# A change to a kernel

A Trainium2 kernel in raw Bass. Each change is traced through the code before it is run; then its result is given, and at the end why.

## The inputs

From the reference program:

~~~python
kernel_name = 'mk_macaron_d1_jaxref_r8_c8e553'
~~~

The reference program's inputs, by name, type and shape:

~~~text
L0_attn_x: float32 [4, 1024, 128]
L0_attn_W_disp: float32 [128, 256]
L0_attn_W_val: float32 [128, 128]
L0_attn_rel_pos_emb: float32 [64, 16]
L0_attn_W_strain: float32 [16, 16]
L0_attn_W_pos: float32 [16, 16]
L0_attn_W_bond: float32 [16, 1]
L0_attn_W_dmg: float32 [16, 16]
L0_attn_b_dmg: float32 [16]
L0_attn_W_dmg_out: float32 [16, 1]
L0_attn_b_dmg_out: float32 [1]
L0_attn_W_cproj: float32 [128, 128]
L0_ffn_rms_w: float32 [128]
L0_ffn_gate_w: float32 [8, 128]
L0_ffn_W1: float32 [8, 128, 512]
L0_ffn_b1: float32 [8, 512]
L0_ffn_W2: float32 [8, 512, 128]
L0_ffn_b2: float32 [8, 128]
~~~

## The kernel

This version passes the check below. Parts that the changes do not touch are left out, as marked.

~~~python
import concourse.bass as bass
from concourse import mybir
from contextlib import ExitStack
def prog(nc, x, W_disp, W_val, rel_pos_emb, W_strain, W_pos, W_bond, W_dmg, b_dmg, W_dmg_out,
         b_dmg_out, W_cproj, rms_w, gate_w, W1, b1, W2, b2, out):
    fp32 = mybir.dt.float32
    i32 = mybir.dt.int32
    u32 = mybir.dt.uint32
    ALU = mybir.AluOpType
    ACT = mybir.ActivationFunctionType
    AX = mybir.AxisListType
    B, T, D = x.shape
    HORIZON, BD = rel_pos_emb.shape
    H = W_disp.shape[1] // BD
    HS = D // H
    P = 128
    TILES = B * T // P
    TB = T // P
    HH = P // BD
    HALVES = H // HH
    BANK = 512
    NB = T // BANK
    OFFS = 16
    GROUPS = HORIZON // OFFS
    PAD = 16
    LTW = GROUPS * T + HORIZON
    KEYS = 64
    BANDW = KEYS + HORIZON
    LN_EPS = 1e-5
    RMS_EPS = 1e-6
    E, _, FF = W1.shape
    FC = FF // P
    UNROLL = 8
    EARLY = TILES - TB
    FIRST = (0, 0, EARLY)
    COUNT = (TILES, EARLY, TB)
# ... lines 37 to 46 stand in the diff
    ctx = ExitStack()
    with ctx:
        def sb(name, shape, dt=fp32):
# ... lines 50 to 52 left out
        def sem(name):
            return ctx.enter_context(nc.semaphore(name))
        def window(first, dims):
            return bass.AP(tensor=first.tensor, offset=first.offset, ap=[first.ap[0]] + dims)
        X = sb("X", [P, TILES, D])
        YT = sb("YT", [P, B * T])
        A = [sb(f"A{i}", [P, 4, T]) for i in range(4)]
# ... lines 60 to 63 left out
        LTF = [sb("LT0", [P, LTW]), sb("LT1", [P, LTW])]
        LT = [lt[:, 0:GROUPS * T].rearrange("p (g t) -> p g t", g=GROUPS) for lt in LTF]
        R = sb("R", [P, 4 * T + 4 * HH * HORIZON + 2 * 2 * HH * BANDW])
# ... lines 67 to 72 left out
        WT = [R[:, GROUPS * T + i * HH * HORIZON:GROUPS * T + (i + 1) * HH * HORIZON].rearrange(
# ... lines 74 to 78 left out
        LTS_BW = [R[:, i * 2 * HH * BANDW:(i + 1) * 2 * HH * BANDW].rearrange("p (i c) -> p i c", i=2)
# ... lines 80 to 88 left out
        UID = LTF[0][:, 0:TILES * (D + 1)].rearrange("p (n d) -> p n d", d=D + 1)
        U = UID[:, :, 0:D]
        YG = LTF[1][:, 0:TILES * D].rearrange("p (n d) -> p n d", d=D)
# ... lines 92 to 96 left out
        GTAT = (0, 0, 6 * TILES * E)
        GT = [[AF[5][:, GTAT[g] + i * COUNT[g] * E:GTAT[g] + (i + 1) * COUNT[g] * E].rearrange(
            "p (n e) -> p n e", e=E) for i in range(8)] for g in range(3)]
        XS = [AF[4][:, i * (D + 1):(i + 1) * (D + 1)] for i in range(UNROLL)]
# ... lines 101 to 106 left out
        YB = [AF[6][:, (2 + i) * D:(3 + i) * D] for i in range(4)]
        STAT = AF[4][:, 1040:1040 + 6 * TILES].rearrange("p (k n) -> p k n", k=6)
        POS = AF[4][:, 1232:1264].bitcast(u32)
        SCORE = AF[4][:, 1264:1296]
        SMALL = AF[4][:, 1296:1344].rearrange("p (k e) -> p k e", k=6)
        CNTI = AF[4][:, 1344:1352].bitcast(i32)
# ... lines 113 to 120 stand in the diff
        TRI = AF[4][:, 1664:1664 + P]
        COLS = sb("COLS", [P, E + 1 + E * FC])
        B1C = COLS[:, E + 1:E + 1 + E * FC]
        GATEW = sb("GATEW", [P, E])
        IT = sb("IT", [P, 4], i32)
# ... lines 126 to 159 left out
        MX = [pb("MX0", BANK), pb("MX1", BANK)]
        XT = [[MX[k][:, 0:P] for k in range(2)], [ACC[0][:, k * BANK:k * BANK + P] for k in range(2)]]
        DOWN = [ACC[1][:, k * BANK:k * BANK + D] for k in range(2)]
        LOGITS = [CT[:, 0:TILES * E], CT[:, 0:EARLY * E], MX[0][:, 0:TB * E]]
        RANKS = [MX[1][:, 0:2 * TILES * E], CT[:, BANK:BANK + 2 * EARLY * E], MX[1][:, 0:2 * TB * E]]
        xs_d = nc.dram_tensor("sorted_tokens", (SORTED[1] * P, D + 1), fp32, kind="Internal").ap()
        ys_d = nc.dram_tensor("expert_outputs", (B * T + UNROLL * P, D), fp32, kind="Internal").ap()
        flat_d = nc.dram_tensor("exponentials", (P, LTW), fp32, kind="Internal").ap()
        band_d = nc.dram_tensor("band", (TB, P, HH * BANDW), fp32, kind="Internal").ap()
        x_loaded = [sem(f"x_loaded{b}") for b in range(B)]
# ... lines 170 to 175 left out
        yt_ready = sem("yt_ready")
        norm_parts = sem("norm_parts")
        norm_moments = sem("norm_moments")
# ... lines 179 to 184 stand in the diff
        gate_logits = sem("gate_logits")
        gate_exp = sem("gate_exp")
        route_steps = sem("route_steps")
# ... lines 188 to 193 left out
        scattered = sem("scattered")
# ... lines 195 to 197 left out
        y_loaded = [sem(f"y_loaded{i}") for i in range(B)]
        x_arrived = [sem(f"x_arrived{i}") for i in range(UNROLL)]
        y_stored = [sem(f"y_stored{i}") for i in range(4)]
# ... lines 201 to 208 left out
        ffn_added = sem("ffn_added")
# ... lines 210 to 223 left out
        b_used = sem("b_used")
# ... lines 225 to 233 left out
        flat_written = sem("flat_written")
        skewed = sem("skewed")
        v_done = sem("v_done")
        v_ready = sem("v_ready")
        den_done = sem("den_done")
        recip_done = sem("recip_done")
        lts_turned = sem("lts_turned")
        wt_ready = sem("wt_ready")
        band_written = [sem(f"band_written{i}") for i in range(4)]
        bw_loaded = [sem(f"bw_loaded{i}") for i in range(2)]
        strips_done = sem("strips_done")
        num_done = sem("num_done")
        o_ready = sem("o_ready")
        cproj_done = sem("cproj_done")
        x_added = sem("x_added")
        out_stored = sem("out_stored")
        def known(u):
            return isinstance(u, int)
# ... lines 252 to 255 left out
        def columns(m, half):
            return slice(max(lag(m), half * BANK), (half + 1) * BANK)
        def later(sem_name, engine, ph, i, c, back):
            if ph > 0 or not isinstance(i, int) or UNROLL * i + c - back >= 0:
                engine.wait_ge(sem_name, ph * SORTED[0] + UNROLL * i + c - back + 1)
        def slots(engine, slot):
            for i in (0, None, LOOPS):
                held = {}
                if i is None:
                    with engine.Fori(1, LOOPS) as i:
                        for c in range(1, UNROLL + 1):
                            slot(i, c, held)
                else:
                    for c in range(1 if i else -2, UNROLL + 1):
                        slot(i, c, held)
        def inside(ph, i, c):
            return not isinstance(i, int) or 0 <= UNROLL * i + c < SORTED[ph]
        def expert_of(engine, ph, i, t, held):
# ... lines 274 to 290 stand in the diff
                        queue.wait_ge(band_written[blk % 4], 32 * (2 * v + blk // 4 + 1))
                    if v == UNITS - 1 and n >= 2:
                        queue.wait_ge(lts_turned, TB * UNITS)
                    elif 4 * v + n - 1 > 0:
                        queue.wait_ge(num_done, 4 * v + n - 1)
                    if v == 0 and n == 0:
# ... lines 297 to 302 stand in the diff
        def _(sp):
            for b in range(B):
                sp.dma_start(X[:, b * TB:(b + 1) * TB, :],
                             x[b].rearrange("(n p) d -> p n d", p=P)).then_inc(x_loaded[b], 16)
                if b == 0:
                    sp.dma_start(ROWS[0:E, :], gate_w).then_inc(rows_loaded, 16)
                    sp.dma_start(ROWS[E:E + 1, :], rms_w.unsqueeze(0)).then_inc(rows_loaded, 16)
# ... lines 310 to 312 left out
            def clear_sorted():
                sp.dma_start(xs_d.rearrange("(g p n) d -> p g (n d)", p=P, n=UNROLL),
                             SPARE.unsqueeze(1).broadcast_to([P, SORTED[1] // UNROLL, UNROLL * (D + 1)])
                             ).then_inc(xs_cleared, 16)
            def load_experts(ph):
                sp.dma_start(W1F[ph].rearrange("p (e f) -> p e f", e=E), W1.rearrange("e d f -> d e f")
                             ).then_inc(ffn_loaded, 16)
                w2 = W2F[ph].rearrange("p (e c d) -> p e c d", e=E, c=FC)
                for e in range(E):
                    sp.dma_start(w2[:, e, :, :], W2[e].rearrange("(c f) d -> f c d", c=FC)).then_inc(ffn_loaded, 16)
# ... lines 323 to 329 left out
            for h in range(HH):
                rows = slice(h * BD, (h + 1) * BD)
# ... lines 332 to 335 left out
                sp.dma_start(BDMG[rows, :], b_dmg.unsqueeze(1)).then_inc(w_loaded, 16)
# ... lines 337 to 340 left out
            sp.wait_ge(dve_const, 4)
            for hh in range(HALVES):
                for h in range(HH):
# ... lines 344 to 368 stand in the diff
                         ).then_inc(band_cleared, 16)
            def skew(v, hh):
                sp.wait_ge(exp_done, v + 1)
                if v > 0:
                    sp.wait_ge(lts_turned, TB * v)
                sp.dma_start(flat_d, LTF[hh][:, :]).then_inc(flat_written, 16)
                sp.wait_ge(flat_written, 16 * (v + 1))
                skewed_rows = bass.AP(tensor=flat_d.tensor, offset=0,
# ... lines 377 to 383 stand in the diff
                skew(v, v % 2)
# ... lines 385 to 396 stand in the diff
                    for b in range(B - 1):
                        if b == 0:
                            for k in range(4):
                                sp.wait_ge(y_stored[k], 16 * (SORTED[0] + EARLY + E) // 4)
# ... lines 401 to 409 stand in the diff
                sp.wait_ge(y_stored[k], 16 * ((SORTED[0] + SORTED[1]) // 4))
            load_outputs(1, B - 1)
            store(B - 1)
            sp.wait_ge(out_stored, 16 * B)
        @block.gpsimd
        def _(pool):
            pool.memset(SPARE, 0.0).then_inc(spare_cleared, 1)
            pool.iota(IT[:, 0:1], [[0, 1]], base=0, channel_multiplier=1).then_inc(pool_const, 1)
            pool.iota(COLI, [[1, 128]], base=0, channel_multiplier=0).then_inc(pool_const, 1)
            pool.iota(COLSI, [[1, 4], [4, 2], [0, 16]], base=0, channel_multiplier=0).then_inc(pool_const, 1)
            pool.iota(COLBI, [[1, 8], [0, 16]], base=0, channel_multiplier=0).then_inc(pool_const, 1)
            pool.iota(CMI, [[1, HORIZON + 48]], base=-48, channel_multiplier=0).then_inc(pool_const, 1)
            pool.wait_ge(spare_cleared, 1)
            pool.iota(SPAREN[:, :, D:D + 1].bitcast(i32), [[P, UNROLL]], base=B * T, channel_multiplier=1
                      ).then_inc(spare_ready, 1)
            def scatter(g):
                if g < 2:
                    pool.wait_ge(norm_ready, 2 * B * g + 1)
                    pool.iota(UID[:, :, D:D + 1].bitcast(i32), [[P, TILES]], base=0, channel_multiplier=1
# ... lines 429 to 432 left out
                for n in range(FIRST[g], FIRST[g] + COUNT[g]):
                    pool.indirect_dma_start(
                        out=xs_d, out_offset=bass.IndirectOffsetOnAxis(POS[:, n:n + 1], 0),
                        in_=UID[:, n, :], in_offset=None).then_inc(scattered, 16)
            def outputs(ph, first, last):
                for t in range(first, last):
                    pool.wait_ge(y_ready, SORTED[0] * ph + t + 1)
                    pool.indirect_dma_start(
                        out=ys_d, out_offset=bass.IndirectOffsetOnAxis(XS[t % UNROLL][:, D:D + 1].bitcast(u32), 0),
# ... lines 442 to 447 stand in the diff
                if not (known(u) and u == 0 and m < 2):
                    pool.wait_ge(d_used, QUADS * u + m - 1)
                lo = lag(m)
# ... lines 451 to 455 left out
                pool.tensor_tensor(DQ[m % 2][:, 0:n, lo:T], one, other, ALU.subtract).then_inc(diff_d, 1)
            for u in (0, 1):
                for m in range(QUADS):
                    difference(u, u, m)
            with pool.Fori(1, B) as b:
                for hh in range(HALVES):
                    for m in range(QUADS):
                        difference(2 * b + hh, hh, m)
            scatter(1)
            outputs(1, 0, SCATTER_LATE)
            scatter(2)
# ... lines 467 to 472 stand in the diff
                    act.wait_ge(gate_logits, B * ph + b - 1)
                if ph == 1 and b == B - 1:
                    for half in range(2):
                        last = act.activation(UT[1][b % 2][:, half * BANK:(half + 1) * BANK], MX[half][:, :], ACT.Copy)
                    last.then_inc(u_evacuated, 1)
                else:
                    act.activation(UT[ph][b % 2], ACC[b % 2][:, :], ACT.Copy).then_inc(u_evacuated, 1)
# ... lines 480 to 482 left out
            def expert(ph, i, c, held):
                if inside(ph, i, c + 2):
                    e = expert_of(act, ph, i, c + 2, held)
                    later(up_done, act, ph, i, c + 2, 2)
                    act.activation(W1C[ph][(c + 2) % 2], W1F[ph][:, bass.ds(e * FF, FF)], ACT.Copy).then_inc(w1_ready, 1)
                if inside(ph, i, c + 1):
# ... lines 489 to 496 stand in the diff
            act.wait_ge(ffn_loaded, 16 * (E + 2))
            slots(act, lambda i, c, held: expert(0, i, c, held))
            act.wait_ge(consts_ready, 1)
# ... lines 500 to 507 stand in the diff
            def gelu_damage(u, m):
                act.wait_ge(diff_d, QUADS * u + m + 1)
                quad = DQ[m % 2][:, 0:3 if m == 0 else 4, lag(m):T]
                act.activation(quad, quad, ACT.Gelu, bias=BDMG[:, :], scale=-1.0 if negated(m) else 1.0
                               ).then_inc(gelu_d, 1)
            def gelu_bond(u, m):
                act.wait_ge(diff_b, QUADS * u + m + 1)
                quad = BQ[m % 2][:, 0:3 if m == 0 else 4, lag(m):T]
                act.activation(quad, quad, ACT.Gelu).then_inc(gelu_b, 1)
            def damage(u, hh, jg):
                act.wait_ge(d_used, QUADS * u + 4 * jg + 4)
                if jg == 0 and not (known(u) and u < 2):
                    act.wait_ge(skewed, SKEWS * (u - 1))
                    act.wait_ge(den_done, 2 * (u - 1))
                act.activation(LT[hh][:, jg, :], SD[:, :], ACT.Tanh, bias=BOUTH[:, :], scale=0.5
                               ).then_inc(tanh_done, 1)
            def exponentials(v, hh):
                act.wait_ge(shifted, 2 * v + 2)
                act.activation(LT[hh][:, :, :], LT[hh][:, :, :], ACT.Exp).then_inc(exp_done, 1)
            def unit(u, hh, v):
                for m in range(QUADS):
# ... lines 529 to 532 left out
                    if m == 2 and v is not None:
                        exponentials(v, 1 - hh)
            unit(0, 0, None)
            unit(1, 1, 0)
# ... lines 537 to 554 stand in the diff
                    gate_exponentials(2)
        @block.vector
        def _(dve):
            dve.memset(WC[:, :, :], 0.0).then_inc(dve_const, 1)
            dve.memset(VF[:, :], 0.0).then_inc(dve_const, 1)
            dve.memset(LTF[0][:, TILES * (D + 1):LTW], 0.0).then_inc(dve_const, 1)
# ... lines 561 to 572 left out
            dve.tensor_copy(COLS[:, :], MX[0][:, 0:E + 1 + E * FC]).then_inc(weights_ready, 1)
# ... lines 574 to 576 left out
            def attention_constants():
# ... lines 578 to 593 left out
                for kind in range(2):
                    for k in range(4):
                        step(dve.tensor_scalar(WSEL[:, kind, k, :], COL[:, 0:32], -8.0 * k, ITF[:, 2:3],
                                               ALU.add, ALU.is_equal))
                        step(dve.tensor_scalar(WSEL[:, kind, k, :], WSEL[:, kind, k, :], WCOL[:, kind:kind + 1],
                                               None, ALU.mult))
                step(dve.tensor_scalar(COLB, COLB, ITF[:, 2:3], None, ALU.is_equal))
                for kind in range(2):
                    step(dve.tensor_tensor(BDW[:, kind, :].rearrange("p (h c) -> p h c", c=BD),
                                           COLB.rearrange("p (h c) -> p h c", c=BD),
                                           WREP[:, kind, :].unsqueeze(1).broadcast_to([P, HH, BD]), ALU.mult))
                dve.tensor_copy(WPOSR, WPOS.unsqueeze(1).broadcast_to([BD, HH, BD])).then_inc(consts_ready, 1)
                dve.wait_ge(pe_const, 2)
                dve.tensor_copy(RELT, MX[0][0:BD, 0:HORIZON]).then_inc(weights_ready, 1)
                dve.wait_ge(pe_const, 3)
                dve.tensor_copy(WDT.rearrange("p h c -> p (h c)"), MX[1][:, 0:HALVES * P]).then_inc(weights_ready, 1)
                dve.wait_ge(pe_const, 4)
# ... lines 611 to 646 stand in the diff
                routed[0] += 1
                dve.wait_ge(route_steps, routed[0])
            def spread(table, n):
                return table.unsqueeze(2).broadcast_to([P, n, E])
            def route_shift(g):
                n, cols = COUNT[g], slice(FIRST[g], FIRST[g] + COUNT[g])
# ... lines 653 to 657 left out
                rstep(dve.tensor_reduce(STAT[:, 0, cols], lg, AX.X, ALU.max))
                dve.tensor_tensor(GT[g][0], lg, spread(STAT[:, 0, cols], n), ALU.subtract).then_inc(gate_shifted, 1)
# ... lines 660 to 667 left out
            def route_score(g):
                cols, gt = slice(FIRST[g], FIRST[g] + COUNT[g]), GT[g]
                dve.wait_ge(gate_exp, g + 1)
                rstep(dve.tensor_reduce(STAT[:, 2, cols], gt[1], AX.X, ALU.add))
                rstep(dve.reciprocal(STAT[:, 3, cols], STAT[:, 2, cols]))
                rstep(dve.tensor_scalar(SCORE[:, cols], STAT[:, 3, cols], 0.5, None, ALU.mult))
# ... lines 674 to 696 left out
            def route_places(g, src, ends):
# ... lines 698 to 700 left out
                rstep(dve.tensor_scalar(SMALL[:, 5, :], SMALL[:, 4, :], float(P), float(ROWS0[g] * P),
                                        ALU.mult, ALU.add))
                rstep(dve.tensor_tensor(gt[7], gt[src], gt[4], ALU.subtract))
                rstep(dve.tensor_tensor(gt[7], gt[7], before, ALU.add))
                rstep(dve.tensor_tensor(gt[7], gt[7], SMALL[:, 5, :].unsqueeze(1).broadcast_to([P, n, E]), ALU.add))
                rstep(dve.tensor_tensor(gt[7], gt[7], gt[3], ALU.mult))
                rstep(dve.tensor_reduce(STAT[:, 0, cols], gt[7], AX.X, ALU.add))
                dve.tensor_copy(POS[:, cols], STAT[:, 0, cols]).then_inc(route_ready, 1)
            def route_experts(g, ends):
                k = COUNT[g] + E
                tiles = slice(ROWS0[g], ROWS0[g] + k)
                marks = MARKS[g].rearrange("p (k e) -> p k e", e=E)
                rstep(dve.tensor_tensor(marks, COL[:, 0:k].unsqueeze(2).broadcast_to([P, k, E]),
                                        ends.unsqueeze(1).broadcast_to([P, k, E]), ALU.is_ge))
                rstep(dve.tensor_reduce(EIDF[:, tiles], marks, AX.X, ALU.add))
                dve.tensor_scalar(EID[:, tiles], EIDF[:, tiles], float(E - 1), None, ALU.min).then_inc(eid_ready, 1)
# ... lines 717 to 728 stand in the diff
                    e = expert_of(dve, ph, i, c + 1, held)
                    later(up_done, dve, ph, i, c + 1, 0)
                    later(silu_done, dve, ph, i, c + 1, 2)
                    dve.tensor_tensor(HB[k].rearrange("p (f t) -> p f t", t=P),
                                      CT[:, k * BANK:(k + 1) * BANK].rearrange("p (f t) -> p f t", t=P),
                                      B1C[:, bass.ds(e * FC, FC)].unsqueeze(2).broadcast_to([P, FC, P]),
                                      ALU.add).then_inc(biased, 1)
                if inside(ph, i, c + 2):
# ... lines 737 to 739 left out
                    dve.tensor_scalar(XST[k], XT[ph][k], COLS[:, E:E + 1], None, ALU.mult).then_inc(xt_ready, 1)
                    if c < UNROLL or ph > 0:
                        expert_of(dve, ph, i, c + 2, held)
                if inside(ph, i, c):
                    k = c % 4
                    e = expert_of(dve, ph, i, c, held)
                    later(down_done, dve, ph, i, c, 0)
# ... lines 747 to 759 stand in the diff
                    dve.wait_ge(diff_d, QUADS * (u - 1))
                at = PAD + half * BANK
                bank = MX[half] if known(u) and u == 0 else MX[1]
                dve.tensor_copy(DNOW[hh][:, at - PAD + 2:at - PAD + 2 + BANK], bank[:, :])
                dve.tensor_copy(DPAD[hh][:, at:at + BANK], bank[:, :]).then_inc(dpad_ready, 1)
# ... lines 765 to 768 left out
            def difference(u, m):
                if not (known(u) and u == 0 and m < 2):
                    dve.wait_ge(b_used, QUADS * u + m - 1)
# ... lines 772 to 779 left out
            def logits(u, hh, jg):
                dve.wait_ge(tanh_done, 4 * u + jg + 1)
                dve.wait_ge(b_used, QUADS * u + 4 * jg + 4)
# ... lines 783 to 790 left out
            def out_rows(v, half):
# ... lines 792 to 794 left out
                dve.tensor_tensor(RD[:, cols], MX[half][:, :], RD[:, cols], ALU.mult).then_inc(o_ready, 1)
            def add_x(v, vb, half):
                dve.wait_ge(cproj_done, 2 * v + half + 1)
                first = vb * TB + half * TB // 2
# ... lines 799 to 801 left out
            def task(m, hh, v, vb, u=None, nxt=False):
                if v is not None:
                    if m == 0:
# ... lines 805 to 811 left out
                        dve.tensor_reduce(SPREAD, M8[:, :, :].unsqueeze(2).unsqueeze(4).broadcast_to(
                            [P, TB, OFFS, HH, 1]), AX.X, ALU.max).then_inc(max_done, 1)
# ... lines 814 to 821 left out
                    if m == 2:
                        dve.wait_ge(v_done, v + 1)
                        if known(v) and v == 0:
                            dve.wait_ge(band_cleared, 16)
                        vals = MX[0][:, :].rearrange("p (n r q e) -> p n r q e", n=TB, r=2, q=4)
# ... lines 827 to 831 left out
                if v is not None:
                    if m in (3, 4):
                        half = m - 3
                        dve.wait_ge(den_done, 2 * v + half + 1)
                        dve.reciprocal(RD[:, half * BANK:(half + 1) * BANK], MX[half][:, :]).then_inc(recip_done, 1)
# ... lines 837 to 845 stand in the diff
                    if m == 12:
                        add_x(v, vb, 0)
# ... lines 848 to 858 left out
            def unit(u, hh, v, vb, v2, vb2, nxt):
                copy_bond(u)
                difference(u, 0)
                if v2 is not None:
                    task(15, 1 - hh, v2, vb2)
                for m in range(1, QUADS):
                    if m % 4 == 1 and m > 1:
                        logits(u, hh, m // 4 - 1)
                    if m == 1 and v is not None:
# ... lines 868 to 898 stand in the diff
            dve.wait_ge(ffn_loaded, 2 * 16 * (E + 2))
            held = {}
            for c in range(-2, SORTED[1] + 1):
                expert(1, 0, c, held)
                for half in range(2):
                    if c == NUMERATORS[half] + 1:
                        out_rows(UNITS - 1, half)
                    if c == ADD_X[half]:
# ... lines 907 to 919 stand in the diff
                if c == ROUTE + 2:
# ... lines 921 to 930 stand in the diff
            pe.wait_ge(rows_loaded, 48)
            pe.transpose(MX[0][:, 0:E + 1 + E * FC], ROWS[:, :], IDENT[0:E + 1 + E * FC, 0:E + 1 + E * FC]).then_inc(pe_const, 1)
            pe.wait_ge(weights_ready, 2)
            def attention_constants():
                pe.wait_ge(consts_ready, 1)
                pe.wait_ge(w_loaded, WL)
                pe.transpose(MX[0][0:BD, 0:HORIZON], REL[:, :], IDENT[0:HORIZON, 0:HORIZON]).then_inc(pe_const, 1)
                for hh in range(HALVES):
                    last = pe.transpose(MX[1][:, hh * P:(hh + 1) * P], WDISP[:, hh * P:(hh + 1) * P], IDENT[:, :])
                last.then_inc(pe_const, 1)
                pe.wait_ge(weights_ready, 4)
                pe.matmul(MX[0][:, 0:HORIZON], WPOSR[:, :, :].rearrange("p h c -> p (h c)"), RELT[:, :],
# ... lines 943 to 950 left out
            def turn(r, b):
                pe.wait_ge(norm_ready, B * r + b + 1)
                for n in range(TB):
                    to = MX[n // 4][:, n % 4 * P:(n % 4 + 1) * P] if (r, b) == (2, B - 1) else \
                        ACC[b % 2][:, n * P:(n + 1) * P]
                    last = pe.transpose(to, U[:, b * TB + n, :], IDENT[:, :])
                last.then_inc(u_transposed, 1)
            def gate_matmuls(ph, b, g):
                pe.wait_ge(u_evacuated, B * ph + b + 1)
                for n in range(TB):
                    at = (b * TB + n - FIRST[g]) * E
                    last = pe.matmul(LOGITS[g][:, at:at + E], UT[ph][b % 2][:, n * P:(n + 1) * P], GATEW[:, :],
                                     start=True, stop=True)
                last.then_inc(gate_logits, 1)
            def gate(ph, b):
                if b >= 2:
                    pe.wait_ge(u_evacuated, B * ph + b - 1)
                turn(2 * ph, b)
                gate_matmuls(ph, b, ph)
# ... lines 970 to 975 left out
            def expert(ph, i, c, held):
# ... lines 977 to 985 left out
                if inside(ph, i, c + 2):
                    k = (c + 2) % 2
                    pe.wait_ge(x_arrived[(c + 2) % UNROLL],
                               16 * ((SORTED[0] // UNROLL) * ph + i + (c + 2) // UNROLL + 1))
                    later(xt_ready, pe, ph, i, c + 2, 2)
                    pe.transpose(XT[ph][k], XS[(c + 2) % UNROLL][:, 0:D], IDENT[:, :]).then_inc(x_turned, 1)
# ... lines 992 to 1017 left out
            def bond(u, b, hh):
                if not (known(u) and u == 0):
                    pe.wait_ge(diff_b, QUADS * u)
# ... lines 1021 to 1037 left out
            def reduce_damage(u, m):
                if m % 4 == 0 and not (known(u) and u == 0 and m == 0):
                    pe.wait_ge(tanh_done, 4 * u + m // 4)
                pe.wait_ge(gelu_d, QUADS * u + m + 1)
                reduce(m, 1, DQ[m % 2], SD).then_inc(d_used, 1)
            def reduce_bond(u, m):
                if m % 4 == 0 and not (known(u) and u == 0 and m == 0):
                    pe.wait_ge(logits_ready, 4 * u + m // 4)
                pe.wait_ge(gelu_b, QUADS * u + m + 1)
# ... lines 1047 to 1050 left out
                reduce(m, 0, BQ[m % 2], SB).then_inc(b_used, 1)
# ... lines 1052 to 1067 left out
            def values(v, vb, hh):
# ... lines 1069 to 1071 left out
                last.then_inc(v_done, 1)
# ... lines 1073 to 1082 left out
            def numerators(v, c):
                pe.wait_ge(bw_loaded[c % 2], 16 * (2 * v + c // 2 + 1))
                bands = LTS_BW[c - 2].rearrange("p i (h c) -> p i h c", h=HH) if v == UNITS - 1 and c >= 2 else \
                    BW[c % 2]
                def strip(i, z, r, q, bank, at, first, width, start):
                    blk = 2 * c + i
# ... lines 1089 to 1094 left out
                for n, z in enumerate((0, 1) if c % 2 == 0 else (1, 0)):
                    if n:
                        pe.wait_ge(strips_done, 4 * v + c + 1)
                    for i in range(2):
                        blk = 2 * c + i
# ... lines 1100 to 1118 left out
            def piece(m, hh, v, vb, u=None, nxt=None):
# ... lines 1120 to 1154 left out
                if 6 <= m <= 9 and some:
                    if m == 6:
                        pe.wait_ge(skewed, SKEWS * (v + 1))
                    for blk in (2 * (m - 6), 2 * (m - 6) + 1):
                        if blk >= 2:
                            pe.wait_ge(wt_ready, TB * v + blk - 1)
                        elif lead:
                            pe.wait_ge(max_part, 8 * u + blk + 1)
                        else:
                            pe.wait_ge(recip_done, 2 * v + blk + 1)
                        turn_skewed(v, blk)
                if m == 10 and lead:
                    if some:
                        pe.wait_ge(wt_ready, TB * v + TB)
# ... lines 1169 to 1172 left out
                if m == 11 and some:
                    if lead:
                        pe.wait_ge(max_part, 8 * u + 4)
                    else:
                        pe.wait_ge(wt_ready, TB * v + TB)
# ... lines 1178 to 1198 left out
            def unit(u, hh, v, vb, nxt):
                for m in range(QUADS):
                    if m == QUADS - 1 and nxt is not None:
                        bond(u + 1, nxt, 1 - hh)
                    reduce_damage(u, m)
                    piece(m, hh, v, vb, u, nxt)
                    reduce_bond(u, m)
            for half in range(2):
                damage_half(0, 0, 0, half)
            bond(0, 0, 0)
            pe.wait_ge(g0_ready, 2)
# ... lines 1210 to 1221 stand in the diff
            pe.wait_ge(ffn_loaded, 2 * 16 * (E + 2))
            held = {}
            for c in range(-2, SORTED[1] + 1):
                if c == EARLY + E:
                    pe.wait_ge(eid_ready, 3)
                expert(1, 0, c, held)
                for half in range(2):
                    if c == NUMERATORS[half]:
                        numerators(UNITS - 1, 2 * half)
                        numerators(UNITS - 1, 2 * half + 1)
                    if c == CPROJ[half]:
                        cproj(UNITS - 1, 1, half)
                if c == TURN:
                    turn(2, B - 1)
                if c == GATE:
# ... lines 1237 to 1259 left out
~~~

## The check

Each version is built for the chip and then run in the instruction-level simulator with its race detector on. The run must end, and the outputs must be finite and agree with the reference within bounds. A version can fail by a data race, a semaphore race, a deadlock, NaN or inf, wrong values, a read of memory that it has not written, or a refusal by the build. The simulator fills memory that was never written with NaN and refuses most reads of bytes that still belong to an earlier tile.

## Change 1, to the kernel above

~~~diff
--- before.py
+++ after.py
@@ -37,10 +37,11 @@
     SORTED = (TILES + E, TILES + 2 * E)
     ROWS0 = (0, 0, EARLY + E)
     LOOPS = SORTED[0] // UNROLL - 1
-    NUMERATORS, CPROJ = (6, 10), (8, 12)
-    ADD_X, TURN, GATE, SHIFT, RANK, ROUTE = (9, 13), 16, 17, 18, 20, 21
-    SCATTER_LATE = 27
-    ADD_EARLY = 43
+    NUMERATORS, CPROJ = (7, 11), (9, 13)
+    ADD_X, TURN, GATE, SHIFT, RANK, ROUTE = (10, 14), 17, 18, 19, 20, 21
+    SCATTER_LATE = 25
+    ADD_EARLY = 38
+    NORMS = (((0, 1), (2, 3)), ((0,), (1, 2, 3)), ((0, 1, 2), (3,)))
     UNITS = 2 * B
     QUADS = 16
     SKEWS = 16
@@ -113,8 +114,10 @@
         EIDF = AF[4][:, 1352:1400]
         EID = AF[4][:, 1400:1448].bitcast(i32)
         PARTS = AF[4][:, 1448:1496].rearrange("p (n k) -> p n k", k=6)
-        MOMENTS = AF[4][:, 1496:1512].rearrange("p (n k) -> p n k", k=2)
-        ARG, ROOT, STEP = (AF[4][:, 1512 + 8 * k:1520 + 8 * k] for k in range(3))
+        STEP = AF[4][:, 1448:1496]
+        ARG = AF[4][:, 1496:1528]
+        MOMENTS = AF[4][:, 1920:1984].rearrange("p (n k) -> p n k", k=2)
+        ROOT, BIAS = AF[4][:, 1984:2016], AF[4][:, 2016:2048]
         MARKS = [AF[2][:, 0:SORTED[0] * E], AF[5][:, GTAT[2]:GTAT[2] + (EARLY + E) * E],
                  AF[4][:, 1792:1792 + (TB + E) * E]]
         ONES = AF[4][:, 1536:1536 + P]
@@ -179,6 +182,8 @@
         norm_args = sem("norm_args")
         norm_roots = sem("norm_roots")
         norm_newton = sem("norm_newton")
+        norm_biased = sem("norm_biased")
+        late_added = sem("late_added")
         norm_ready = sem("norm_ready")
         u_transposed = sem("u_transposed")
         u_evacuated = sem("u_evacuated")
@@ -274,17 +279,22 @@
             if t not in held:
                 held[t] = engine.value_load(EID[0:1, bass.ds(UNROLL * i + t, 1)], min_val=0, max_val=E - 1)
             return held[t]
+        def norm_group(r, g):
+            return sum(len(groups) for groups in NORMS[0:r]) + g + 1
+        def wt_slot(v, n):
+            return YT[:, (n - 4) * BANK:(n - 3) * BANK].rearrange("p (h j) -> p h j", h=HH) \
+                if v == UNITS - 1 and n >= 4 else WT[n % 4]
         def band_slot(v, n):
             return LTS_BW[n - 2] if v == UNITS - 1 and n >= 2 else BWF[n % 2]
-        def bands(queue, v):
-            for op in ("w0", "w1", "w2", "w3", "r0", "w4", "w5", "r1", "w6", "w7", "r2", "r3"):
+        def bands(queue, v, ops=("w0", "w1", "w2", "w3", "r0", "w4", "w5", "r1", "w6", "w7", "r2", "r3")):
+            for op in ops:
                 n = int(op[1])
                 if op[0] == "w":
                     queue.wait_ge(wt_ready, TB * v + n + 1)
                     for z in range(P // KEYS):
                         to = bass.AP(tensor=band_d.tensor, offset=(n * P + z * KEYS) * HH * BANDW,
                                      ap=[[HH * BANDW + 1, KEYS], [BANDW, HH], [1, HORIZON]])
-                        queue.dma_start(to, WT[n % 4][z * KEYS:(z + 1) * KEYS, :, :]
+                        queue.dma_start(to, wt_slot(v, n)[z * KEYS:(z + 1) * KEYS, :, :]
                                      ).then_inc(band_written[n % 4], 16)
                 else:
                     for blk in (2 * n, 2 * n + 1):
@@ -297,6 +307,9 @@
                         queue.wait_ge(xs_cleared, 32)
                     queue.dma_start(band_slot(v, n), band_d[2 * n:2 * n + 2].rearrange("i s c -> s i c")
                                  ).then_inc(bw_loaded[n % 2], 16)
+        def load_tile(queue, ph, i, c):
+            queue.dma_start(XS[c], xs_d[bass.ds((UNROLL * i + c) * P, P), :] if ph == 0 else
+                            xs_d[(UNROLL * i + c) * P:(UNROLL * i + c + 1) * P, :]).then_inc(x_arrived[c], 16)
         block = ctx.enter_context(nc.Block())
         WL = 16 * (1 + 5 * HH + 4 + 2 * HH)
         @block.sync
@@ -344,25 +357,24 @@
                     row = 32 * (h % 4) + 16 * (h // 4)
                     first = (hh * HH + h) * HS
                     sp.dma_start(WC[row:row + HS, hh, :], W_cproj[first:first + HS, :]).then_inc(w_loaded, 16)
-            def load_tile(ph, i, c):
-                sp.dma_start(XS[c], xs_d[bass.ds((UNROLL * i + c) * P, P), :] if ph == 0 else
-                             xs_d[(UNROLL * i + c) * P:(UNROLL * i + c + 1) * P, :]).then_inc(x_arrived[c], 16)
             def load_outputs(ph, b):
                 sp.dma_start(YG[:, b * TB:(b + 1) * TB, :],
                              ys_d[b * T:(b + 1) * T, :].rearrange("(n p) d -> p n d", p=P)).then_inc(y_loaded[b], 16)
             def sorted_tiles():
                 sp.wait_ge(scattered, 16 * TILES)
                 for c in range(UNROLL):
-                    load_tile(0, 0, c)
+                    load_tile(sp, 0, 0, c)
                 with sp.Fori(0, LOOPS) as i:
                     for c in range(UNROLL):
                         sp.wait_ge(y_stored[c % 4], 16 * (2 * i + c // 4 + 1))
-                        load_tile(0, i + 1, c)
+                        load_tile(sp, 0, i + 1, c)
                 for k in range(4):
                     sp.wait_ge(y_stored[k], 16 * (SORTED[0] // 4))
                 for b in range(B):
                     load_outputs(0, b)
             sorted_tiles()
+            for b in range(B):
+                sp.wait_ge(y_loaded[b], 16)
             clear_sorted()
             sp.dma_start(band_d.rearrange("n s c -> s n c"),
                          VF[:, 0:HH * BANDW].unsqueeze(1).broadcast_to([P, TB, HH * BANDW])
@@ -377,7 +389,7 @@
                                       ap=[[HH * LTW + 1, OFFS], [LTW, HH], [T + OFFS, GROUPS], [1, T]])
                 sp.dma_start(LTS, skewed_rows).then_inc(skewed, 16)
             def store(b):
-                sp.wait_ge(ffn_added, B + b + 1)
+                sp.wait_ge(ffn_added, b + 2)
                 sp.dma_start(out[b].rearrange("(n p) d -> p n d", p=P),
                              X[:, b * TB:(b + 1) * TB, :]).then_inc(out_stored, 16)
             for v in range(UNITS - 1):
@@ -385,12 +397,15 @@
                 bands(sp, v)
             sp.wait_ge(d_used, QUADS * UNITS)
             load_experts(1)
-            skew(UNITS - 1, 1)
-            sp.wait_ge(v_done, UNITS)
             sp.wait_ge(diff_d, QUADS * UNITS)
             load_biases(1)
-            sp.wait_ge(scattered, 16 * (TILES + EARLY))
-            for n in range(SORTED[1]):
+            skew(UNITS - 1, 1)
+            bands(sp, UNITS - 1, ("w0", "w1", "w2", "w3", "w4", "w5", "w6", "w7", "r0", "r1"))
+            for n in range(UNROLL, SORTED[1]):
+                if n == UNROLL + 2:
+                    bands(sp, UNITS - 1, ("r2",))
+                if n == UNROLL + 4:
+                    bands(sp, UNITS - 1, ("r3",))
                 if n == EARLY + E:
                     sp.wait_ge(scattered, 16 * 2 * TILES)
                 if n == SORTED[1] - UNROLL:
@@ -401,9 +416,8 @@
                             sp.wait_ge(den_done, 2 * UNITS)
                             sp.wait_ge(flat_written, 16 * UNITS)
                         load_outputs(1, b)
-                if n >= UNROLL:
-                    sp.wait_ge(y_stored[n % 4], 16 * ((SORTED[0] + n - UNROLL) // 4 + 1))
-                load_tile(1, n // UNROLL, n % UNROLL)
+                sp.wait_ge(y_stored[n % 4], 16 * ((SORTED[0] + n - UNROLL) // 4 + 1))
+                load_tile(sp, 1, n // UNROLL, n % UNROLL)
             for b in range(B - 1):
                 store(b)
             for k in range(4):
@@ -442,6 +456,12 @@
                         in_=YB[t % 4], in_offset=None).then_inc(y_stored[t % 4], 16)
             scatter(0)
             outputs(0, 0, SORTED[0])
+            for b in range(1, B):
+                pool.wait_ge(y_loaded[b], 16)
+                for n in range(b * TB, (b + 1) * TB):
+                    last = pool.scalar_tensor_tensor(X[:, n, :], YG[:, n, :], SCORE[:, n:n + 1], X[:, n, :],
+                                                     ALU.mult, ALU.add)
+                last.then_inc(late_added, 1)
             def difference(u, hh, m):
                 if m == 0:
                     pool.wait_ge(dpad_ready, 2 * u + 2)
@@ -467,6 +487,12 @@
             outputs(1, SCATTER_LATE, SORTED[1])
         @block.scalar
         def _(act):
+            def apply_norm(r, b):
+                act.wait_ge(norm_biased, norm_group(r, [b in batches for batches in NORMS[r]].index(True)))
+                for n in range(b * TB, (b + 1) * TB):
+                    last = act.activation(U[:, n, :], X[:, n, :], ACT.Identity, bias=BIAS[:, n:n + 1],
+                                          scale=ROOT[:, n:n + 1])
+                last.then_inc(norm_ready, 1)
             def evacuate(ph, b):
                 act.wait_ge(u_transposed, 2 * B * ph + b + 1)
                 if b >= 2:
@@ -489,8 +515,11 @@
                     later(biased, act, ph, i, c + 1, 0)
                     later(down_done, act, ph, i, c + 1, 2)
                     act.activation(HS_[ph][(c + 1) % 2], HB[(c + 1) % 2], ACT.Silu).then_inc(silu_done, 1)
-            for b in range(B):
-                evacuate(0, b)
+            for batches in NORMS[0]:
+                for b in batches:
+                    apply_norm(0, b)
+                for b in batches:
+                    evacuate(0, b)
             gate_exponentials(0)
             act.wait_ge(eid_ready, 1)
             act.wait_ge(weights_ready, 6)
@@ -500,8 +529,11 @@
             def tokens(b):
                 act.wait_ge(u_transposed, B + b + 1)
                 act.activation(YT[:, b * T:(b + 1) * T], ACC[b % 2][:, :], ACT.Copy).then_inc(yt_ready, 1)
-            for b in range(B):
-                tokens(b)
+            for batches in NORMS[1]:
+                for b in batches:
+                    apply_norm(1, b)
+                for b in batches:
+                    tokens(b)
             act.wait_ge(weights_ready, 6)
             act.activation(G0[:, 0:1], BDMG[:, :], ACT.Gelu).then_inc(g0_ready, 1)
             act.activation(G0[:, 1:2], PCOL[:, HORIZON - 1:HORIZON], ACT.Gelu).then_inc(g0_ready, 1)
@@ -537,18 +569,24 @@
             with act.Fori(1, B) as b:
                 for hh in range(HALVES):
                     unit(2 * b + hh, hh, 2 * b + hh - 1)
-            exponentials(UNITS - 1, 1)
+            for b in range(B - 1):
+                apply_norm(2, b)
             for b in range(B - 1):
                 evacuate(1, b)
+            exponentials(UNITS - 1, 1)
             gate_exponentials(1)
-            bands(act, UNITS - 1)
             act.wait_ge(eid_ready, 2)
+            act.wait_ge(scattered, 16 * (TILES + EARLY))
+            for c in range(UNROLL):
+                load_tile(act, 1, 0, c)
             act.wait_ge(ffn_loaded, 2 * 16 * (E + 2))
             held = {}
             for c in range(-2, SORTED[1] + 1):
                 if c == EARLY + E - 2:
                     act.wait_ge(eid_ready, 3)
                 expert(1, 0, c, held)
+                if c == TURN - 1:
+                    apply_norm(2, B - 1)
                 if c == TURN:
                     evacuate(1, B - 1)
                 if c == SHIFT:
@@ -611,36 +649,39 @@
                 dve.tensor_copy(PCOL[:, :], MX[0][:, 0:HORIZON]).then_inc(weights_ready, 1)
                 dve.wait_ge(pe_const, 5)
                 dve.tensor_copy(F[:, :, :, :].rearrange("p h k c -> p (h k c)"), MX[1][:, :]).then_inc(weights_ready, 1)
-            def norm(r, b, rms):
+            def moments(r, b):
                 n = B * r + b + 1
                 for t in range(TB):
                     last = dve.bn_stats(PARTS[:, t, :], X[:, b * TB + t, :])
                 last.then_inc(norm_parts, 1)
                 dve.wait_ge(norm_parts, n)
                 for t in range(TB):
-                    last = dve.bn_aggr(MOMENTS[:, t, :], PARTS[:, t, :])
+                    last = dve.bn_aggr(MOMENTS[:, b * TB + t, :], PARTS[:, t, :])
                 last.then_inc(norm_moments, 1)
                 dve.wait_ge(norm_moments, n)
+            def roots(r, g, rms):
+                n = norm_group(r, g)
+                first, last = NORMS[r][g][0] * TB, (NORMS[r][g][-1] + 1) * TB
+                arg, root, bias = (x[:, first:last] for x in (ARG, ROOT, BIAS))
+                step_ = STEP[:, 0:last - first]
                 slope, base = (1.0 + RMS_EPS, RMS_EPS * LN_EPS) if rms else (1.0, LN_EPS)
-                dve.tensor_scalar(ARG, MOMENTS[:, :, 1], slope, base, ALU.mult, ALU.add).then_inc(norm_args, 1)
+                dve.tensor_scalar(arg, MOMENTS[:, first:last, 1], slope, base, ALU.mult, ALU.add).then_inc(norm_args, 1)
                 dve.wait_ge(norm_args, n)
-                bits = ROOT.bitcast(i32)
-                dve.tensor_scalar(bits, ARG.bitcast(i32), 1, None, ALU.logical_shift_right).then_inc(norm_roots, 1)
+                bits = root.bitcast(i32)
+                dve.tensor_scalar(bits, arg.bitcast(i32), 1, None, ALU.logical_shift_right).then_inc(norm_roots, 1)
                 dve.wait_ge(norm_roots, 2 * n - 1)
                 dve.tensor_scalar(bits, bits, -1.0, float(0x5f3759df), ALU.mult, ALU.add).then_inc(norm_roots, 1)
                 dve.wait_ge(norm_roots, 2 * n)
                 k = 9 * (n - 1)
                 for i in range(3):
-                    dve.tensor_tensor(STEP, ROOT, ROOT, ALU.mult).then_inc(norm_newton, 1)
+                    dve.tensor_tensor(step_, root, root, ALU.mult).then_inc(norm_newton, 1)
                     dve.wait_ge(norm_newton, k + 3 * i + 1)
-                    dve.scalar_tensor_tensor(STEP, STEP, -0.5, ARG, ALU.mult, ALU.mult).then_inc(norm_newton, 1)
+                    dve.scalar_tensor_tensor(step_, step_, -0.5, arg, ALU.mult, ALU.mult).then_inc(norm_newton, 1)
                     dve.wait_ge(norm_newton, k + 3 * i + 2)
-                    dve.scalar_tensor_tensor(ROOT, STEP, 1.5, ROOT, ALU.add, ALU.mult).then_inc(norm_newton, 1)
+                    dve.scalar_tensor_tensor(root, step_, 1.5, root, ALU.add, ALU.mult).then_inc(norm_newton, 1)
                     dve.wait_ge(norm_newton, k + 3 * i + 3)
-                for t in range(TB):
-                    last = dve.tensor_scalar(U[:, b * TB + t, :], X[:, b * TB + t, :], MOMENTS[:, t, 0:1],
-                                             ROOT[:, t:t + 1], ALU.subtract, ALU.mult)
-                last.then_inc(norm_ready, 1)
+                dve.scalar_tensor_tensor(bias, MOMENTS[:, first:last, 0], -1.0, root, ALU.mult, ALU.mult
+                                         ).then_inc(norm_biased, 1)
             routed = [0]
             def rstep(ins):
                 ins.then_inc(route_steps, 1)
@@ -717,12 +758,14 @@
                 dve.wait_ge(eid_ready, g + 1)
             def route(g):
                 route_shift(g)
+                if g == 1:
+                    task(2, 0, UNITS - 1, B - 1)
                 route_pick(g)
-                route_score(g)
                 src = route_sums(g)
                 ends = route_ends(g, src)
                 route_places(g, src, ends)
                 route_experts(g, ends)
+                route_score(g)
             def expert(ph, i, c, held):
                 if inside(ph, i, c + 1):
                     k = (c + 1) % 2
@@ -747,13 +790,14 @@
                     if ph > 0 or not isinstance(i, int) or UNROLL * i + c - 4 >= 0:
                         dve.wait_ge(y_stored[k], 16 * ((SORTED[0] // 4) * ph + 2 * i + c // 4))
                     dve.tensor_tensor(YB[k], DOWN[c % 2], B2S[ph][:, bass.ds(e * D, D)], ALU.add).then_inc(y_ready, 1)
-            def add_outputs(ph, b):
-                dve.wait_ge(y_loaded[b], 16 * (ph + 1))
-                for n in range(b * TB, (b + 1) * TB):
-                    last = dve.scalar_tensor_tensor(X[:, n, :], YG[:, n, :], SCORE[:, n:n + 1], X[:, n, :],
-                                                    ALU.mult, ALU.add)
-                last.then_inc(ffn_added, 1)
-                dve.wait_ge(ffn_added, B * ph + b + 1)
+            def add_outputs(ph, first, last):
+                for n in range(first, last):
+                    if n % TB == 0:
+                        dve.wait_ge(y_loaded[n // TB], 16 * (ph + 1))
+                    added = dve.scalar_tensor_tensor(X[:, n, :], YG[:, n, :], SCORE[:, n:n + 1], X[:, n, :],
+                                                     ALU.mult, ALU.add)
+                    if n % TB == TB - 1:
+                        added.then_inc(ffn_added, 1)
             def copy_damage(u, hh, half):
                 dve.wait_ge(damage_proj_done, 2 * u + half + 1)
                 if not (known(u) and u < 2):
@@ -837,9 +881,9 @@
                     if 6 <= m <= 9:
                         for blk in (2 * (m - 6), 2 * (m - 6) + 1):
                             dve.wait_ge(lts_turned, TB * v + blk + 1)
-                            if not (known(v) and v == 0 and blk < 4):
+                            if not (known(v) and (v == 0 and blk < 4 or v == UNITS - 1 and blk >= 4)):
                                 dve.wait_ge(band_written[blk % 4], 32 * (2 * v + blk // 4))
-                            dve.tensor_copy(WT[blk % 4], MX[blk % 2][:, :].rearrange("p (j h) -> p h j", h=HH)
+                            dve.tensor_copy(wt_slot(v, blk), MX[blk % 2][:, :].rearrange("p (j h) -> p h j", h=HH)
                                             ).then_inc(wt_ready, 1)
                     if m == 11:
                         out_rows(v, 0)
@@ -868,31 +912,38 @@
                         logits(v, 1 - hh, 3)
                     difference(u, m)
                     task(m - 1, hh, v, vb, u, nxt)
-            for b in range(B):
-                dve.wait_ge(x_loaded[b], 16)
-                norm(0, b, True)
+            for g, batches in enumerate(NORMS[0]):
+                for b in batches:
+                    dve.wait_ge(x_loaded[b], 16)
+                    moments(0, b)
+                roots(0, g, True)
             route(0)
             attention_constants()
             dve.wait_ge(ffn_loaded, 16 * (E + 2))
             slots(dve, lambda i, c, held: expert(0, i, c, held))
-            for b in range(B):
-                add_outputs(0, b)
-                norm(1, b, False)
+            add_outputs(0, 0, TB)
+            dve.wait_ge(ffn_added, 1)
+            moments(1, 0)
+            roots(1, 0, False)
+            for b in range(1, B):
+                dve.wait_ge(late_added, b)
+                moments(1, b)
+            roots(1, 1, False)
             for half in range(2):
                 copy_damage(0, 0, half)
             for u in range(UNITS):
                 v = u - 1 if u > 0 else None
                 v2 = u - 2 if u > 1 else None
                 unit(u, u % 2, v, (u - 1) // 2, v2, (u - 2) // 2, u < UNITS - 1)
+            dve.wait_ge(b_used, QUADS * UNITS - 1)
+            for b in range(B - 1):
+                moments(2, b)
+            dve.wait_ge(flat_written, 16 * (UNITS - 1))
+            roots(2, 0, True)
             task(15, 1, UNITS - 2, B - 1)
             logits(UNITS - 1, 1, 3)
             for m in (0, 1):
                 task(m, 0, UNITS - 1, B - 1)
-            dve.wait_ge(flat_written, 16 * (UNITS - 1))
-            for b in range(B - 1):
-                norm(2, b, True)
-                if b == 0:
-                    task(2, 0, UNITS - 1, B - 1)
             route(1)
             for m in range(3, 10):
                 task(m, 0, UNITS - 1, B - 1)
@@ -907,13 +958,14 @@
                         add_x(UNITS - 1, B - 1, half)
                 if c == ADD_X[1]:
                     dve.wait_ge(x_added, 2 * UNITS)
-                    norm(2, B - 1, True)
+                    moments(2, B - 1)
+                if c == ADD_X[1] + 1:
+                    roots(2, 1, True)
                 if c == SHIFT:
                     route_shift(2)
                 if c == SHIFT + 1:
                     route_pick(2)
                 if c == ROUTE:
-                    route_score(2)
                     src = route_sums(2)
                 if c == ROUTE + 1:
                     ends = route_ends(2, src)
@@ -921,10 +973,10 @@
                     route_places(2, src, ends)
                 if c == ROUTE + 3:
                     route_experts(2, ends)
-                if c == ADD_EARLY:
-                    for b in range(B - 1):
-                        add_outputs(1, b)
-            add_outputs(1, B - 1)
+                    route_score(2)
+                if c >= ADD_EARLY:
+                    add_outputs(1, min(EARLY, 3 * (c - ADD_EARLY)), min(EARLY, 3 * (c - ADD_EARLY) + 3))
+            add_outputs(1, EARLY, TILES)
         @block.tensor
         def _(pe):
             pe.wait_ge(consts_ffn, 1)
@@ -1210,12 +1262,17 @@
             for u in range(UNITS):
                 v = u - 1 if u > 0 else None
                 unit(u, u % 2, v, (u - 1) // 2, (u + 1) // 2 if u < UNITS - 1 else None)
-            for m in range(5):
-                piece(m, 0, UNITS - 1, B - 1)
-            for b in range(B - 1):
-                gate(1, b)
+            piece(0, 0, UNITS - 1, B - 1)
+            for b in (0, 1):
+                turn(2, b)
+            piece(1, 0, UNITS - 1, B - 1)
+            gate_matmuls(1, 0, 1)
+            turn(2, 2)
+            for b in (1, 2):
+                gate_matmuls(1, b, 1)
+            piece(2, 0, UNITS - 1, B - 1)
             ranks(1)
-            for m in range(5, 10):
+            for m in range(3, 10):
                 piece(m, 0, UNITS - 1, B - 1)
             pe.wait_ge(wt_ready, TB * UNITS)
             pe.wait_ge(eid_ready, 2)
~~~

### Trace

1. Hunks in order.
- Constants: interleave points, SCATTER_LATE, ADD_EARLY, NORMS.
- AF[4]: PARTS/STEP 1448:1496, ARG 1496:1528, MOMENTS 1920:1984, ROOT, BIAS to 2048.
- Semaphores: norm_biased and late_added added.
- Bands: wt_slot puts blocks 4..7 of the last unit in YT; op order becomes a parameter; load_tile takes a queue.
- SP: y_loaded waits before clear_sorted; v_done wait gone; last bands on SP; tiles from n=8.
- Pool: adds batches 1..3 of phase 0 into X.
- ACT: writes U (apply_norm); exponentials(7) moves later; ACT loads tiles 0..7.
- DVE: moments/roots split, route_score moved to the end, add_outputs by tile, wt_slot, tail reordered.
- PE: tail reordered, with turns and gates between pieces.

2. Sizes. POS has 32 columns, so TILES=32, B=4, TB=8, T=1024, E=8, D=128, EARLY=24, SORTED=(40,48). MARKS[2] ends at 1792+128=1920, where MOMENTS starts; BIAS ends at 2048. ONES starts at 1536, after ARG. GT[0] fills 2048 columns of AF[5], which suggests AF width 2048. The AF definition is left out. The new fields are disjoint, except that STEP covers PARTS.

3. Does STEP on PARTS race? bn_aggr reads PARTS and norm_moments is waited before roots. The last Newton step is waited before the next bn_stats. STEP needs at most 24 of 48 columns. Closed.

4. Norm counts. norm_group gives 1,2 / 3,4 / 5,6; norm_roots is waited at 2n-1 and 2n, norm_newton at 9(n-1)+1..9, each with matching increments. ACT waits norm_biased, incremented by the last writer of BIAS; ROOT was waited before it. -mean*root+root*x equals the old formula.

5. Can DVE overwrite ROOT/BIAS while ACT reads them? If BQ[0] covers AF[4], difference(0,0) is the danger. It follows copy_bond, after PE's first bond. PE's turn(1,b) calls are in left-out lines ahead of that bond; each waits norm_ready, now posted by ACT after its reads. On the printed lines this is closed if all four turns come first.

6. U in round 2 lies in LTF[0]. roots(2,0) waits `flat_written` 16*7, which covers unit 6; DVE has already waited den_done for unit 6 in tasks 3 and 4. ACT inherits both through norm_biased 5. Round 1 inherits y_loaded, hence scatter(0) completion.

7. moments(2,0) now starts after `b_used` 127 instead of 128. Step 14 used the even BQ buffer, step 15 the odd. Its count also depends on diff_b for step 14, posted by a later DVE instruction than the last add_x of batches 0..2, so the X reads are ordered.

8. Does turn(2,1) overwrite PSUM that logits(7,1,3) still reads? norm_ready no longer implies that logits. piece(0) precedes the turns. Its body is left out, but it likely waits `logits_ready` for that logits. On that reading the bank is free. ACT's tanh precedes apply_norm on its own queue.

9. Tail progress. ACT: apply 0..2, evacuate 0,1,2, exponentials. evacuate(1,2) needs gate_logits 5, from gate_matmuls(1,0), which needs u_evacuated 5. turn(2,2) reuses ACC[0] after that same wait. DVE runs tasks 0,1 without ACT's exp; task(2) needs piece(≤2), before ranks(1); ranks needs the pick after task(2). No cycle.

10. Pool adds: operands are SBUF, with a [P,1] fp32 scalar. SCORE was written before DVE's y_ready instructions, hence before y_loaded. Each core uses its own partitions. DVE waits late_added b for b=1,2,3. ffn_added is 1 after batch 0; store(b) waits b+2, reaching 5 for b=3. Correct.

11. route_score after places: it reads gt[1]. Printed later writers touch gt[7], SMALL, STAT 0; MARKS[1] starts at 1536, just past GT[1]. route_sums is left out.

12. Interleave. moments(2,3) c=14, roots 15, apply 16, turn 17, gate 18, shift 19, pick 20, ranks on PE at 20, sums 21, places 23. PE's ranks follow expert(20), which gives DVE what it needs at c=20. scatter(2) follows output 24; SP's scattered wait at n=32 needs only earlier tiles. At c=38 DVE waits y_loaded[0] 32; SP needs tile 31 stored, long since ready. c=45 reaches tile 24; later ranges are empty.

13. x_arrived: ACT loads tiles 0..7 after scattered 16*56; SP's n=8 waits y_stored of tile 0, so it is ordered behind the ACT load.

14. Bands for v=7: w0..w7 now precede r0. r0 waits band_written[0] ≥ 32*15=480, while w4 adds to the same semaphore up to 512. DVE's wait before block 4 is gone. Can w4's increments meet the wait? The Trainium skill's DMA page says two in-flight DMAs sharing a semaphore can do this on the chip. The simulator's view is a separate matter.

15. Testing step 14 against the unchanged code: r0 and r2 of the last unit both add to bw_loaded[0] from one queue, r2 waits only band_written and `lts_turned`, and PE waits for 240 of 256. That version passes, so the check accepts ordered increments from one queue. All v=7 band writes are on SP, the same shape. The suspicion weakens without vanishing.

16. YT 0:2048 holds batches 0 and 1; values(7) reads batch 3. The dropped v_done may have guarded load_biases against something: diff_d was already implied by d_used. Where B2S[1] lies is left out, so a clash with values(7) cannot be shown.

17. SP's r2 at n=10 and r3 at n=12 need y_stored up to tile 3; PE needs them at c=11. No deadlock.

18. Weighing: nothing certain fails. The riskiest new access is r0's read of band_d behind the shared band_written count, closed by single-queue order as in step 15; next is the missing v_done. A pass is the likelier forecast.

Verdict before the run: it passes the check (chance of passing: 62 in 100).

### Result

The version was refused by the build.

~~~text
ValueError: I-1001: Engine Pool is invalid for TensorScalarPtr instruction. Must be DVE. A scalar_tensor_tensor runs only on the Vector engine (DVE), and the compiler refuses the program. Use nc.vector.scalar_tensor_tensor
  line 1313, in kernel: prog(nc, *args)
  line 428, in prog: @block.gpsimd
  line 462, in _: last = pool.scalar_tensor_tensor(X[:, n, :], YG[:, n, :], SCORE[:, n:n + 1], X[:, n, :],
~~~

## Trying a fix

The message names line 462, `last = pool.scalar_tensor_tensor(X[:, n, :], YG[:, n, :], SCORE[:, n:n + 1], X[:, n, :],`, under `@block.gpsimd`: it is a `scalar_tensor_tensor`, which the build allows only on DVE. The change set this off by moving the phase 0 adds of batches 1 to 3 from DVE to Pool. No count or order is involved. The repair must compute YG * SCORE + X on Pool, which keeps the offload. The kernel already runs `pool.tensor_tensor`, so a product with SCORE broadcast over D, followed by a sum, avoids the `scalar_tensor_tensor`. The sum reads the product, so a semaphore must stand between them. No other printed Pool line is a `scalar_tensor_tensor`; the remaining `scalar_tensor_tensor` lines are on `dve`.

~~~diff
--- before.py
+++ after.py
@@ -185,4 +185,5 @@
         norm_biased = sem("norm_biased")
         late_added = sem("late_added")
+        late_scaled = sem("late_scaled")
         norm_ready = sem("norm_ready")
         u_transposed = sem("u_transposed")
@@ -459,8 +460,10 @@
             for b in range(1, B):
                 pool.wait_ge(y_loaded[b], 16)
-                for n in range(b * TB, (b + 1) * TB):
-                    last = pool.scalar_tensor_tensor(X[:, n, :], YG[:, n, :], SCORE[:, n:n + 1], X[:, n, :],
-                                                     ALU.mult, ALU.add)
-                last.then_inc(late_added, 1)
+                tiles = slice(b * TB, (b + 1) * TB)
+                pool.tensor_tensor(YG[:, tiles, :], YG[:, tiles, :],
+                                   SCORE[:, tiles].unsqueeze(2).broadcast_to([P, TB, D]), ALU.mult
+                                   ).then_inc(late_scaled, 1)
+                pool.wait_ge(late_scaled, b)
+                pool.tensor_tensor(X[:, tiles, :], YG[:, tiles, :], X[:, tiles, :], ALU.add).then_inc(late_added, 1)
             def difference(u, hh, m):
                 if m == 0:
~~~

Both instructions are plain tensor_tensor, as in `difference`. `late_scaled` reaches b before sum b, and `late_added` still reaches 1, 2, 3. Scaling YG in place is harmless: DVE reads only batch 0, and the phase 1 load replaces the rest. The build refusal hid every run-time fault. The main one feared is w4 adding to `band_written[0]` before r0's wait for 480; a left-out overlap is another. That keeps the chance moderate. Chance of passing: 54 in 100.

The patched version failed with a semaphore race.

~~~text
SemaphoreRace: SP (I-611) waits for semaphore $192 band_written0 >= 480, which can be met by SP (I-586) (incremented it to 464), SP (I-587) (incremented it to 480) and also by SP (I-598) (incremented it to 496), SP (I-599) (incremented it to 512): on hardware the wait may pass after either.
~~~

### A second try, on top of the first

The first fault is gone: the version now builds and runs, and a fault it hid shows. The last unit's r0 waits for `band_written0` >= 480, 32*(14+0+1). The two w0 DMAs, I-586 and I-587, bring 464 and 480. The changed order puts w4 before r0, so I-598 and I-599 bring 496 and 512, ordered neither after the wait nor after w0's increments. This is the hazard of step 14. The repair issues w4, w5 after r0's waits and w6, w7 after r1's, as the default order does; that also puts num_done 27 and 28 before those overwrites of band_d. On `bw_loaded`, r2 and r3 can add before PE's wait for 240, so as a precaution each first waits for 240.

~~~diff
--- before.py
+++ after.py
@@ -303,4 +303,5 @@
                     if v == UNITS - 1 and n >= 2:
                         queue.wait_ge(lts_turned, TB * UNITS)
+                        queue.wait_ge(bw_loaded[n % 2], 16 * (2 * v + n // 2))
                     elif 4 * v + n - 1 > 0:
                         queue.wait_ge(num_done, 4 * v + n - 1)
@@ -402,5 +403,5 @@
             load_biases(1)
             skew(UNITS - 1, 1)
-            bands(sp, UNITS - 1, ("w0", "w1", "w2", "w3", "w4", "w5", "w6", "w7", "r0", "r1"))
+            bands(sp, UNITS - 1, ("w0", "w1", "w2", "w3", "r0", "w4", "w5", "r1", "w6", "w7"))
             for n in range(UNROLL, SORTED[1]):
                 if n == UNROLL + 2:
~~~

Every increment above 480 on `band_written0` to `band_written3` now follows the SP wait that counts to 480. The added waits need 16*(14+1)=240 from r0 and r1, issued earlier on SP, so they cannot block; r2 and r3 then follow the counted increments. `wt_slot` and the late r2, r3 stay. The remaining risk is a further hidden fault, chiefly the dropped `v_done` wait or buffers in left-out lines. Chance of passing: 66 in 100.

The patched version passed the check.

The run confirms the restored order and the Pool pair together; the patched version was not run on a chip. The reorder cures the race. It gives up issuing w4 to w7 ahead of r0, though `wt_slot` stays; separate semaphores for blocks 4 to 7 could have kept that order. The `bw_loaded` waits were not tested alone: step 15's unchanged version passed without them, and r2 and r3 now wait for r0 and r1 to land.

## Why change 1 failed

The deciding rule of the first fault comes from the build's message. Before the change these adds stood in `add_outputs` as `dve.scalar_tensor_tensor`, and their engine protected them. One such call on Pool is enough for the refusal, whatever its operands or counts.

The second fault falls under the rule for a wait for at least a count: an increment that it does not count, and that could meet it in place of one counted, is safe only when ordered after the wait or after the increments counted. Issue from one queue gives neither, because a DMA's packets may be spread over engines, across which nothing is ordered. Before the change w4 was issued after r0's waits, and DVE too waited for w0's writes before it filled block 4.

On a chip. The build refuses this version, so no program exists and nothing reaches a chip.

The trace in hindsight. Step 10 went wrong. It checked memory ("operands are SBUF, with a [P,1] fp32 scalar") and the order of SCORE, but assumed that Pool accepts the instruction. In the printed code every other `scalar_tensor_tensor` is called on `dve`, while Pool is shown with `tensor_tensor`, `iota`, `memset` and DMAs. The new engine raised the legality question before any ordering question.

Step 14 asked the right second question, and the first try's run confirmed its suspicion. Step 18 is unsound: it closes the case by "single-queue order", but the Trainium skill's page "DMA: Bandwidth & Descriptors" says that completion is not FIFO per issuing engine and that two DMAs in flight should not share a semaphore. The likeness to `bw_loaded` in step 15 did not show that the check accepts every pair of DMAs that share a semaphore on one queue, and a likeness orders nothing on a chip. The patched version takes w4 to w7 out of that position.

To carry over. When a change moves an instruction to another engine, such as a `scalar_tensor_tensor` from the Vector engine to Pool, check that the new engine may execute it at all, besides checking its operands and semaphores; and do not take issue from one queue as an order between DMAs that share a semaphore.
